# A change to a kernel

A Trainium2 kernel in raw Bass. Each change is traced through the code before it is run; then its result is given, and at the end why.

## The inputs

From the reference program:

~~~python
kernel_name = 'mk_xattn_ffn_d1_seqx_r2_6088c4'
~~~

The reference program's inputs, by name, type and shape:

~~~text
x: float32 [2, 2048, 512]
ctx_1024: float32 [2, 128, 512]
mask_Bx1xSxS2_fk0: float32 [2, 1, 2048, 128]
L0_xattn_wq_w: float32 [512, 512]
L0_xattn_wq_b: float32 [512]
L0_xattn_wk_w: float32 [512, 512]
L0_xattn_wk_b: float32 [512]
L0_xattn_wv_w: float32 [512, 512]
L0_xattn_wv_b: float32 [512]
L0_xattn_wo_w: float32 [512, 512]
L0_xattn_wo_b: float32 [512]
L0_ffn_w_freq_real: float32 [512, 512]
L0_ffn_w_freq_imag: float32 [512, 512]
L0_ffn_bias: float32 [512]
~~~

## The kernel

This version passes the check below. Parts that the changes do not touch are left out, as marked.

~~~python
from contextlib import ExitStack
import concourse.bass as bass
from concourse import mybir
ALU = mybir.AluOpType
ACT = mybir.ActivationFunctionType
AX = mybir.AxisListType
F32 = mybir.dt.float32
F32R = mybir.dt.float32r
F16 = mybir.dt.float16
D = 512
NB = 2
S = 2048
KEYS = 128
CH = 256
NC = NB * S // CH
NS = 4 * NC
V0, V1 = 2, NS + 16
NEG = 1e9
MASK_SCALE = 1e-9 / 32.0 ** 0.5 / 8.0
EPS = 1e-5
NX = 7
NM = 4
NT = 2
NZ = 3
NO = 8
SQ = 8.0
SO = 16.0
# ... lines 28 to 71 left out
def stats_slot(c, t):
    return 3 + t if c == 4 else 4 * (c - 4) + 2 + t
def small_slot(c):
    return 2 if c == 3 else 4 * (c - 3)
def hi_slot(c):
    return 3 if c == 3 else 5 if c == 4 else 4 * (c - 3)
def lo_slot(c):
    return 3 if c == 3 else 4 * (c - 3) + 2
def bo_slot(c):
    return c + 5 if c < 5 else 4 * (c - 3) + 3
def build(nc, x, xt, ctx_in, mask, wq, bq, wk, bk, wv, bv, wo, bo, lparts, tables, bf, eye, sums, pick, out):
    fills, front, slots = plan()
    at = {f: n for n, f in enumerate(fills)}
    with ExitStack() as stack:
        def sem(name):
            return stack.enter_context(nc.semaphore(name))
        base = 16512
        top = nc.sbuf_usable_end
        stack.enter_context(nc.sbuf_tensor("arena", [128, (top - base) // 4 - 16], F32))
        pos = [base]
        def sb(name, shape, dt, where=None):
            n = 2 if dt == F16 else 4
            for s in shape[1:]:
                n *= s
            n = (n + 31) // 32 * 32
            a = pos[0] if where is None else where
            if where is None:
                pos[0] += n
            assert a + n <= top, (name, a + n, top)
            return nc.alloc_sbuf_tensor_at(name, shape, dt, offset=a), a
        xs, _ = sb("xs", [128, NX, 2, D], F32)
        xtr, _ = sb("xtr", [128, NT, 4, CH], F32)
        xth, _ = sb("xth", [128, 2, 4, CH], F16)
        xtl, _ = sb("xtl", [128, 2, 4, CH], F16)
        srow, _ = sb("srow", [128, 2, CH], F16)
        wz, _ = sb("wz", [128, D], F16)
        stok, _ = sb("stok", [128, 2, 2, 128], F32)
        wqh, _ = sb("wqh", [128, 4, D], F16)
        wql, _ = sb("wql", [128, 4, D], F16)
        woh, _ = sb("woh", [128, 4, D], F16)
        wol, _ = sb("wol", [128, 4, D], F16)
        qh, _ = sb("qh", [128, 2, 4, CH], F16)
        ql, _ = sb("ql", [128, 2, 4, CH], F16)
        qs0, a_qs = sb("qs0", [128, 4, 4, CH], F16)
        qs1, _ = sb("qs1", [128, 4, 4, CH], F16)
        qs = [qs0, qs1]
        ks, _ = sb("ks", [128, 4, 4, NB, KEYS], F16)
        vs, _ = sb("vs", [128, NB, D], F32)
        ident, _ = sb("ident", [128, 128], F32)
        ms, _ = sb("ms", [128, NM, 2, KEYS], F32)
        zs, _ = sb("zs", [128, NZ, 2, 4, KEYS], F32)
        pt, a_pt = sb("pt", [128, 2, 4, CH], F32)
        rec, a_rec = sb("rec", [128, 2, CH], F32)
        rzb, _ = sb("rzb", [128, 2, 8, 32], F32)
# ... lines 126 to 128 left out
        x1, a_x1 = sb("x1", [128, NO, D], F32)
        x1nh, _ = sb("x1nh", [128, 2, D], F16)
        x1nl, _ = sb("x1nl", [128, 2, D], F16)
        x1h, _ = sb("x1h", [128, 2, 4, 128], F16)
        x1l, _ = sb("x1l", [128, 2, 4, 128], F16)
        mh, _ = sb("mh", [128, 4, D], F16)
        ml, _ = sb("ml", [128, 4, D], F16)
        assert pos[0] == a_x1 + 32768
        tb, _ = sb("tb", [128, 4, D // 2], F32)
        od, _ = sb("od", [128, 2, D // 2], F32)
        mf, _ = sb("mf", [128, D], F32)
        bob, _ = sb("bob", [128, D], F32)
        bfb, _ = sb("bfb", [128, D], F32)
        selh, _ = sb("selh", [128, 128], F16)
        selb, _ = sb("selb", [128, 128], F32)
        bkc, _ = sb("bkc", [128, 4], F32)
        half, _ = sb("half", [128, 2, 2], F32)
        st1, _ = sb("st1", [128, 2, 6], F32)
        ag1, _ = sb("ag1", [128, 2, 2, 2], F32)
        ve1, _ = sb("ve1", [128, 2], F32)
        rs1, _ = sb("rs1", [128, 4, 2], F32)
        h16, _ = sb("h16", [128, 2, 2], F16)
        st2, _ = sb("st2", [128, 2, 6], F32)
        ag2, _ = sb("ag2", [128, 2, 2], F32)
        ve2, _ = sb("ve2", [128, 2], F32)
        rs2, _ = sb("rs2", [128, NO], F32)
        stu, _ = sb("stu", [128, 6], F32)
        agu, _ = sb("agu", [128, 2], F32)
        nmin, _ = sb("nmin", [128, 4, 8], F32)
        nbias, _ = sb("nbias", [128, 4, 8], F32)
        zsum, _ = sb("zsum", [128, 4, 8], F32)
        rz, _ = sb("rz", [128, 4, 8], F32)
        us, a_us = sb("us", [128, 4, D], F32)
        wvs, a_wv = sb("wvs", [128, 4, D], F32)
        wks, _ = sb("wks", [128, 4, D], F32, a_pt)
        cxs, _ = sb("cxs", [128, NB, D], F32, a_ch)
        cxt, _ = sb("cxt", [128, 4, NB, KEYS], F32, a_cl)
        kbd, _ = sb("kbd", [128, 2, 4, 4, KEYS], F16, a_qs)
        bvb, _ = sb("bvb", [128, D], F32, a_cn)
        bqb, _ = sb("bqb", [128, D], F32, a_rec)
        kh, _ = sb("kh", [128, 4, NB, KEYS], F16)
        kl, _ = sb("kl", [128, 4, NB, KEYS], F16)
        lp, _ = sb("lp", [128, 16, 512], F32, a_x1)
        wqs, _ = sb("wqs", [128, 4, D], F32, a_us)
        wos, _ = sb("wos", [128, 4, D], F32, a_wv)
        bank = [stack.enter_context(nc.psum_tensor(f"bank{i}", [128, 512], F32)) for i in range(8)]
        A, PB, CX, G = bank[0:2], bank[2:4], bank[4], bank[5:8]
        d_x = [sem(f"d_x{i}") for i in range(NX)]
        d_m = [sem(f"d_m{i}") for i in range(NM)]
        d_q = [sem(f"d_q{i}") for i in range(2)]
        d_o = [sem(f"d_o{i}") for i in range(NO)]
        d_eye, d_cx, d_wv, d_wo, d_bb = (sem(f"d_{n}") for n in ("eye", "cx", "wv", "wo", "bb"))
# ... lines 181 to 183 left out
        d_ks, kb_hi, kb_lo, p_kz = sem("d_ks"), sem("kb_hi"), sem("kb_lo"), sem("p_kz")
        d_xt = [sem(f"d_xt{i}") for i in range(NT)]
        d_lp = [sem(f"d_lp{i}") for i in range(4)]
        d_t2 = [sem(f"d_t2{i}") for i in range(2)]
        g_done, sc_done, pt_done, pv_done = (sem(n) for n in ("g_done", "sc_done", "pt_done", "pv_done"))
        g_hi, ex_done, pt_copied, ch_done = (sem(n) for n in ("g_hi", "ex_done", "pt_copied", "ch_done"))
        w_hi, rc_done = sem("w_hi"), sem("rc_done")
        h1_done, h2_done, st_done, wz_hi = (sem(n) for n in ("h1_done", "h2_done", "st_done", "wz_hi"))
        g_free, tt_done, eq_done, mn_done = (sem(n) for n in ("g_free", "tt_done", "eq_done", "mn_done"))
        rz_done, cn_done, s1_done, a1_done, s2_done, a2_done, w_lo = (
            sem(n) for n in ("rz_done", "cn_done", "s1_done", "a1_done", "s2_done", "a2_done", "w_lo"))
        u_done, wz_lo, l0_done, m_hi, m_lo, b_zero, l2_done = (sem(n) for n in ("u_done", "wz_lo", "l0_done", "m_hi", "m_lo", "b_zero", "l2_done"))
        p_l1, p_l2, p_zero = (sem(n) for n in ("p_l1", "p_l2", "p_zero"))
        p_const, p_ms, p_nb, p_cl, p_st, p_xb, p_r2, p_x1b, p_sm, l_done, p_rz = (
            sem(n) for n in ("p_const", "p_ms", "p_nb", "p_cl", "p_st", "p_xb", "p_r2", "p_x1b", "p_sm", "l_done", "p_rz"))
        hi_count = {}
        for n, f in enumerate(fills):
            if f[0] in ("Q", "U", "M", "K", "W1"):
                hi_count[n] = len(hi_count) + 1
        def tile_of(c, t):
            return 2 * c + t
        x_d = x.rearrange("b (c t p) d -> p (b c) t d", t=2, p=128)
        m_d = mask.rearrange("b o (c t p) k -> p (b o c) t k", t=2, p=128)
        o_d = out.rearrange("b (n p) d -> p (b n) d", p=128)
        def w_view(w):
            return w.rearrange("(k p) n -> p k n", p=128)
        def stack_head(eng, c, j):
            for k, src in enumerate((qh, ql, qh)):
                eng.dma_start(qs[c % 2][32 * k:32 * k + 32, :, j, :],
                              src[32 * j:32 * j + 32, c % 2, :, :]).then_inc(d_q[c % 2], 16)
        def stack_k(eng, between):
            for k in range(3):
                if k == 2:
                    eng.wait_ge(g_free, at["K", 1] + 1)
                else:
                    eng.wait_ge(g_hi, hi_count[at["K", 1]])
                src = kl if k == 2 else kh
                for j in range(4):
                    eng.dma_start(ks[32 * k:32 * k + 32, :, j, :, :],
                                  src[32 * j:32 * j + 32, :, :, :]).then_inc(d_ks, 16)
                between[k]()
        def row(v):
            return v.rearrange("(o n) -> o n", o=1).broadcast_to([128, D])
        block = stack.enter_context(nc.Block())
        @block.sync
        def _(sp):
            def load_x(c):
                if c >= NX:
                    sp.wait_ge(g_free, at["WO", c - NX, 1] + 1)
                sp.dma_start(xs[:, c % NX], x_d[:, c]).then_inc(d_x[c % NX], 16)
            def load_xt(c):
                if c == NT:
                    sp.wait_ge(l0_done, 1)
                elif c > NT:
                    sp.wait_ge(p_l1, c - NT)
                sp.dma_start(xtr[:, c % NT], xt[:, c]).then_inc(d_xt[c % NT], 16)
            def load_mask(c):
                if c >= NM:
                    sp.wait_ge(tt_done, 2 * (4 * (c - NM) + 3) + 2)
                sp.dma_start(ms[:, c % NM], m_d[:, c]).then_inc(d_m[c % NM], 16)
            def stack_q(c):
                sp.wait_ge(g_free, at["Q", c, 3] + 1)
                if c >= 2:
                    sp.wait_ge(sc_done, 2 * (4 * (c - 2) + 3) + 2)
                for j in range(4):
                    stack_head(sp, c, j)
            def turn_x1n(c, t):
                n = tile_of(c, t)
                if c == NC - 1:
                    sp.wait_ge(l2_done, t + 1)
                else:
                    sp.wait_ge(p_l2, n + 1)
                if c >= 1:
                    sp.wait_ge(g_done, at["FF", c - 1, t] + 1)
                for src, dst in ((x1nh, x1h), (x1nl, x1l)):
                    sp.dma_start_transpose(dst[:, t], src[:, t]).then_inc(d_t2[t], 16)
            def store(c, t):
                n = tile_of(c, t)
                sp.wait_ge(g_free, at["FF", c, t] + 1)
                sp.dma_start(o_d[:, n], x1[:, n % NO, :]).then_inc(d_o[n % NO], 16)
            def load_parts(i):
                sp.dma_start(lp[:, 4 * i:4 * i + 4, :], lparts[:, 4 * i:4 * i + 4, :]).then_inc(d_lp[i], 16)
            def load_half(dst, w, i, done):
                n = slice(256 * i, 256 * i + 256)
                sp.dma_start(dst[:, :, n], w_view(w)[:, :, n]).then_inc(done[i], 16)
            load_half(wqs, wq, 0, d_wq)
            load_x(0)
            load_xt(0)
            sp.dma_start(ident[:], eye).then_inc(d_eye, 16)
            sp.dma_start(cxs[:], ctx_in.rearrange("b k d -> k b d")).then_inc(d_cx, 16)
            load_half(wks, wk, 0, d_wk)
            load_x(1)
# ... lines 276 to 281 left out
            load_xt(2)
            load_parts(1)
            load_x(3)
            sp.dma_start(wvs[:], w_view(wv)).then_inc(d_wv, 16)
            sp.dma_start(bvb[:], row(bv)).then_inc(d_bv, 16)
            load_mask(1)
            load_xt(3)
            stack_k(sp, (lambda: load_parts(2), lambda: load_parts(3),
                         lambda: sp.dma_start(tb[:], tables).then_inc(d_tb, 16)))
            load_x(4)
            stack_q(1)
            sp.dma_start(bob[:], row(bo)).then_inc(d_bb, 16)
            sp.dma_start(bfb[:], row(bf)).then_inc(d_bb, 16)
            load_mask(2)
            load_xt(4)
            for v in range(V0, V1):
                c, r = divmod(v, 4)
                if v == 3:
                    sp.wait_ge(g_done, at["V", 1] + 1)
                    sp.dma_start(wos[:], w_view(wo)).then_inc(d_wo, 16)
                if v == 5:
                    stack_q(2)
                if r == 0 and 0 <= c - 3 < NC:
                    turn_x1n(c - 3, 1)
                if r == 0 and 3 <= c + 2 < NC:
                    load_mask(c + 2)
                if r == 0 and 0 <= c - 4 < NC:
                    store(c - 4, 1)
                if r == 0 and 5 <= c + 4 < NC:
                    load_xt(c + 4)
                if r == 3 and 0 <= c - 2 < NC:
                    turn_x1n(c - 2, 0)
                if r == 3 and 5 <= c + 5 < NC:
                    load_x(c + 5)
                if r == 3 and 0 <= c - 3 < NC:
                    store(c - 3, 0)
                if r == 3 and 3 <= c + 2 < NC:
                    stack_q(c + 2)
            for i in range(NO):
                sp.wait_ge(d_o[i], 16 * len(range(i, 2 * NC, NO)))
        @block.tensor
        def _(pe):
            def split_mm(o, pairs):
                mm = []
                for (h, l), (m, n) in pairs:
                    mm += [(h, m), (h, n), (l, m)]
                for i, (a, b) in enumerate(mm):
                    last = pe.matmul(o, a, b, start=(i == 0), stop=(i == len(mm) - 1))
                return last
            def full_mm(o, pairs, first=True):
                for i, (a, b) in enumerate(pairs):
                    last = pe.matmul(o, a, b, start=(first and i == 0), stop=(i == len(pairs) - 1))
                return last
            def stat_rows(o, c):
                pe.wait_ge(p_st, c + 1)
                for t in range(2):
                    last = pe.transpose(o[:, 256 + 128 * t:384 + 128 * t], stok[:, c % 2, t], ident[:])
                return last
            def fill(n):
# ... lines 341 to 358 left out
                elif kind == "W1":
# ... lines 360 to 362 left out
                    pe.matmul(o[:, 0:256], selb[:], bqb[:, n1], start=True, stop=False)
                    pe.wait_ge(w_lo, c + 1)
                    last = full_mm(o[:, 0:256], [(selh[:], w[:, k, n1]) for w in (wqh, wql) for k in range(4)], False)
                elif kind == "ST":
                    last = stat_rows(o, c)
                elif kind == "V":
                    pe.wait_ge(d_wv, 16)
                    last = full_mm(o[:], [(cxt[:, k, c, :], wvs[:, k, :]) for k in range(4)])
                elif kind == "U":
                    pe.wait_ge(l_done, 6 if c < 2 else 12)
                    pe.wait_ge(d_tb, 16)
                    u, dt = divmod(c, 2)
                    for k in range(2):
                        pairs = []
                        for part in range(2):
                            lhs = lp[:, 4 * (2 * u + part), 256 * k + 128 * dt:256 * k + 128 * dt + 128]
# ... lines 379 to 385 left out
                elif kind == "Q":
                    pe.wait_ge(w_lo, f // 2 + 1)
                    if c == 0:
                        pe.wait_ge(l0_done, 1)
                    else:
                        pe.wait_ge(p_l1, c)
# ... lines 392 to 396 left out
                    for i, (a, b) in enumerate(mm):
                        pe.matmul(o[:, 0:256], a, b, start=(i == 0), stop=False)
                    pe.wait_ge(wz_lo, f // 2 + 1)
                    pe.wait_ge(st_done, c + 1)
                    last = pe.matmul(o[:, 0:256], wz[:, g], srow[:, c % 2], start=False, stop=True)
                    if f == 2 and 3 <= c + 1 < NC:
                        last = stat_rows(o, c + 1)
                elif kind == "WO":
                    pe.wait_ge(w_lo, 4)
                    pe.wait_ge(ch_done, 4 * c + 4)
                    pe.wait_ge(p_cl, 4 * c + 4)
                    g = slice(128 * f, 128 * f + 128)
                    last = split_mm(o[:], [((ch[:, c % 2, k, g], cl[:, c % 2, k, g]), (woh[:, k, :], wol[:, k, :]))
                                           for k in range(4)])
                elif kind == "FF":
                    pe.wait_ge(m_lo, 4)
                    pe.wait_ge(d_t2[f], 32 * (c + 1))
                    last = split_mm(o[:], [((x1h[:, f, k, :], x1l[:, f, k, :]), (mh[:, k, :], ml[:, k, :]))
                                           for k in range(4)])
                last.then_inc(g_done, 1)
            def scores(s, t):
                n = 2 * s + t
                c, g = divmod(s, 4)
                if n >= 2:
                    pe.wait_ge(tt_done, n - 1)
                if c == 0:
                    pe.wait_ge(kb_hi, 4 * (g // 2 + 1))
                    pe.wait_ge(kb_lo, 4 * (g // 2 + 1))
                    pe.wait_ge(g_free, at["Q", 0, g] + 1)
                    tok = slice(128 * t, 128 * t + 128)
                    for j in range(4):
                        last = full_mm(A[n % 2][:, 128 * j:128 * j + 128],
                                       [(qh[:, 0, g, tok], kbd[:, 0, g, j, :]), (ql[:, 0, g, tok], kbd[:, 0, g, j, :]),
                                        (qh[:, 0, g, tok], kbd[:, 1, g, j, :])])
                    last.then_inc(sc_done, 1)
                    return
                if s == 4:
                    pe.wait_ge(d_ks, 12 * 16)
                if g == 0:
                    pe.wait_ge(d_q[c % 2], 12 * 16 * ((c + 1) // 2))
                for j in range(4):
                    last = pe.matmul(A[n % 2][:, 128 * j:128 * j + 128], qs[c % 2][0:96, g, j, 128 * t:128 * t + 128],
                                     ks[0:96, g, j, c // (NC // NB), :], start=True, stop=True)
                last.then_inc(sc_done, 1)
# ... lines 441 to 467 left out
            def zeros(count):
                for i in range(count):
                    pe.matmul(CX[:, 0:256], qh[:, 1, 0, 0:128], qh[:, 1, 1, :], start=True, stop=True)
# ... lines 471 to 484 left out
        def _(act):
            def stat_copy(src, c):
                if c == 0:
                    act.wait_ge(p_zero, 3)
                return act.copy(srow[0:64, c % 2], src[0:64, 256:512])
            def hi(n):
                kind, c, *rest = fills[n]
                if kind == "ST":
                    act.wait_ge(g_done, n + 1)
                    stat_copy(G[n % 3], c).then_inc(st_done, 1)
                if n not in hi_count:
                    return
                f = rest[0] if rest else 0
                src = G[n % 3]
                act.wait_ge(g_done, n + 1)
                if kind in ("U", "M"):
                    if c >= 2 or kind == "M":
                        act.wait_ge(g_free, (at[kind, c - 2] if c >= 2 else at["U", c + 2]) + 1)
                    last = act.copy(od[:, c % 2], src[:, 256:512])
                elif kind == "K":
                    if c == 0:
                        act.wait_ge(d_b, 16)
                    for i in range(2):
                        g = 2 * c + i
                        last = act.activation(kh[:, g].rearrange("p b k -> p (b k)"), src[:, 256 * i:256 * i + 256],
                                              ACT.Identity, bias=bkc[:, g:g + 1])
                elif kind == "W1":
                    last = act.copy(wz[:, 256 * c:256 * c + 256], src[:, 0:256])
                elif kind == "Q":
                    if f == 2 and 3 <= c + 1 < NC:
                        stat_copy(src, c + 1).then_inc(st_done, 1)
                    if f == 0 and c == 2:
                        act.wait_ge(sc_done, 8)
                    if f == 0 and c >= 3:
                        act.wait_ge(d_q[c % 2], 12 * 16 * ((c - 1) // 2))
                    last = act.copy(qh[:, c % 2, f, :], src[:, 0:256])
                last.then_inc(g_hi, 1)
            def high_m(c):
                act.wait_ge(g_free, at["M", c] + 1)
                act.activation(mh[:, c, :], mf[:], ACT.Identity, scale=SO / D).then_inc(m_hi, 1)
            def split_hi(c):
                act.wait_ge(d_xt[c % NT], 16 * (c // NT + 1))
                if c >= 2:
                    act.wait_ge(g_done, at["Q", c - 2, 3] + 1)
                act.copy(xth[:, c % 2], xtr[:, c % NT]).then_inc(h1_done, 1)
            def norm_hi2(c, t):
                n = tile_of(c, t)
                act.wait_ge(g_free, at["WO", c, t] + 1)
                if c >= 1:
                    act.wait_ge(d_t2[t], 32 * c)
                act.copy(x1nh[:, t], x1[:, n % NO, :]).then_inc(h2_done, 1)
            def exps(s, t):
                if t == 0:
                    act.wait_ge(p_nb, s + 1)
                for j in range(4):
                    z = zs[:, s % NZ, t, j, :]
                    i = 4 * t + j
                    last = act.activation(z, z, ACT.Exp, bias=nbias[:, s % 4, i:i + 1], scale=-NEG,
                                          accum_out=zsum[:, s % 4, i:i + 1])
                if t == 1:
                    last.then_inc(ex_done, 1)
            def copy_pt(s, f):
                act.wait_ge(pt_done, 2 * s + f + 1)
                if f == 0 and s >= 2:
                    act.wait_ge(pv_done, s - 1)
                act.copy(pt[:, s % 2, 2 * f:2 * f + 2, :], PB[f][:]).then_inc(pt_copied, 1)
            def copy_rec(s):
                act.wait_ge(pv_done, s + 1)
                act.copy(rec[:, s % 2, :], CX[:, 256:512]).then_inc(rc_done, 1)
            def ctx_hi(s):
                c, g = divmod(s, 4)
                act.wait_ge(cn_done, s + 1)
                if g == 0 and c >= 2:
                    act.wait_ge(g_done, at["WO", c - 2, 1] + 1)
                act.copy(ch[:, c % 2, g, :], cn[:, s % 2, :]).then_inc(ch_done, 1)
            act.dma_start(bkc[:], bk).then_inc(d_b, 16)
            act.dma_start(selh[:], sums).then_inc(d_sel, 16)
            act.dma_start(selb[:], pick).then_inc(d_sel, 16)
            act.wait_ge(b_zero, 1)
            act.dma_start(bqb[0:1, :], bq.rearrange("(o n) -> o n", o=1)).then_inc(d_sel, 16)
            def high_q(i):
                n = slice(256 * i, 256 * i + 256)
                act.wait_ge(d_wq[i], 16)
                act.activation(wqh[:, :, n], wqs[:, :, n], ACT.Identity, scale=SQ).then_inc(w_hi, 1)
            high_q(0)
            split_hi(0)
            hi(at["W1", 0])
            high_q(1)
            hi(at["K", 0])
            hi(at["ST", 0])
            hi(at["Q", 0, 0])
            hi(at["Q", 0, 1])
            split_hi(1)
            hi(at["W1", 1])
            hi(at["Q", 0, 2])
            exps(0, 0)
            hi(at["K", 1])
# ... lines 582 to 588 left out
            exps(1, 1)
            hi(at["Q", 1, 2])
            hi(at["Q", 1, 3])
            for v in range(V0, V1):
                c, r = divmod(v, 4)
                held, mids = slots[v][1:]
                if v == 5:
                    act.wait_ge(d_wo, 16)
                    act.activation(woh[:], wos[:], ACT.Identity, scale=SO).then_inc(w_hi, 1)
                if 0 <= v - 4 < NS:
                    copy_rec(v - 4)
                if 2 <= v - 1 < NS:
                    exps(v - 1, 0)
                if 0 <= v - 2 < NS:
                    copy_pt(v - 2, 0)
                    copy_pt(v - 2, 1)
                if 2 <= v - 1 < NS:
                    exps(v - 1, 1)
                if 0 <= v - 4 < NS:
                    ctx_hi(v - 4)
                if 0 <= v - 9 < 4:
                    high_m(v - 9)
                for n in held + mids:
# ... lines 612 to 620 left out
        def _(dve):
            def lo(n):
                kind, c, *rest = fills[n]
                f = rest[0] if rest else 0
                src = G[n % 3]
                if n in hi_count:
                    dve.wait_ge(g_hi, hi_count[n])
                elif kind == "ST":
                    dve.wait_ge(st_done, c + 1)
                else:
                    dve.wait_ge(g_done, n + 1)
                if kind == "CT":
                    last = dve.tensor_copy(cxt[:, :, c], src[:].rearrange("p (k n) -> p k n", k=4))
                elif kind == "V":
                    dve.wait_ge(d_bv, 16)
                    last = dve.tensor_tensor(vs[:, c, :], src[:], bvb[:], ALU.add)
                elif kind == "U":
                    dve.bn_stats(stu[:], src[:, 0:256]).then_inc(u_done, 1)
                    dve.wait_ge(u_done, 2 * c + 1)
                    dve.bn_aggr(agu[:], stu[:]).then_inc(u_done, 1)
                    dve.wait_ge(u_done, 2 * c + 2)
                    for i, o in enumerate((ALU.add, ALU.subtract)):
                        last = dve.scalar_tensor_tensor(out=us[:, c, 256 * i:256 * i + 256], in0=src[:, 0:256],
                                                        scalar=agu[:, 0:1], in1=od[:, c % 2], op0=ALU.subtract, op1=o)
                elif kind == "M":
                    if c >= 1:
                        dve.wait_ge(m_lo, c)
                    for i, o in enumerate((ALU.add, ALU.subtract)):
                        last = dve.tensor_tensor(mf[:, 256 * i:256 * i + 256], src[:, 0:256], od[:, c % 2], o)
                elif kind == "K":
                    for i in range(2):
                        g = 2 * c + i
                        last = dve.scalar_tensor_tensor(
                            out=kl[:, g].rearrange("p b k -> p (b k)"), in0=src[:, 256 * i:256 * i + 256],
                            scalar=bkc[:, g:g + 1], in1=kh[:, g].rearrange("p b k -> p (b k)"),
                            op0=ALU.add, op1=ALU.subtract)
                elif kind == "W1":
                    z = wz[32:64, 256 * c:256 * c + 256]
                    dve.tensor_tensor(z, src[32:64, 0:256], z, ALU.subtract).then_inc(wz_lo, 1)
                    dve.wait_ge(wz_lo, c + 1)
                    dve.engine_nop().then_inc(g_free, 1)
                    return
                elif kind == "ST":
                    dve.engine_nop().then_inc(g_free, 1)
                    return
                elif kind == "Q":
                    last = dve.tensor_tensor(ql[:, c % 2, f, :], src[:, 0:256], qh[:, c % 2, f, :], ALU.subtract)
                elif kind == "WO":
                    n1 = tile_of(c, f)
                    dve.wait_ge(p_xb, n1 + 1)
                    if n1 >= NO:
                        dve.wait_ge(d_o[n1 % NO], 16 * (n1 // NO))
                    last = dve.scalar_tensor_tensor(out=x1[:, n1 % NO, :], in0=src[:], scalar=1.0 / SO,
                                                    in1=xs[:, c % NX, f, :], op0=ALU.mult, op1=ALU.add)
                elif kind == "FF":
                    n1 = tile_of(c, f)
                    dve.wait_ge(p_x1b, n1 + 1)
                    last = dve.scalar_tensor_tensor(out=x1[:, n1 % NO, :], in0=src[:], scalar=rs2[:, n1 % NO:n1 % NO + 1],
                                                    in1=x1[:, n1 % NO, :], op0=ALU.mult, op1=ALU.add)
                last.then_inc(g_free, 1)
            def low_m(c):
                dve.wait_ge(m_hi, c + 1)
                dve.scalar_tensor_tensor(out=ml[:, c, :], in0=mf[:], scalar=SO / D, in1=mh[:, c, :],
                                         op0=ALU.mult, op1=ALU.subtract).then_inc(m_lo, 1)
            def mask_mul(s, t):
                n = 2 * s + t
                c = s // 4
                dve.wait_ge(sc_done, n + 1)
                dve.wait_ge(p_ms, c + 1)
                if t == 0 and s >= NZ:
                    dve.wait_ge(pt_done, 2 * (s - NZ) + 2)
                dve.tensor_tensor(zs[:, s % NZ, t], A[n % 2][:].rearrange("p (h k) -> p h k", h=4),
                                  ms[:, c % NM, t, :].unsqueeze(1).broadcast_to([128, 4, KEYS]),
                                  ALU.mult).then_inc(tt_done, 1)
            def zero_to_neg(s):
                z = zs[:, s % NZ].rearrange("p t h k -> p (t h k)")
                dve.wait_ge(tt_done, 2 * s + 2)
                dve.scalar_tensor_tensor(out=z, in0=z, scalar=0.0, in1=z, op0=ALU.is_equal,
                                         op1=ALU.subtract).then_inc(eq_done, 1)
            def least(s):
                dve.wait_ge(eq_done, s + 1)
                dve.tensor_reduce(nmin[:, s % 4, :], zs[:, s % NZ].rearrange("p t h k -> p (t h) k"),
                                  AX.X, ALU.min).then_inc(mn_done, 1)
            def recip(s):
                dve.wait_ge(ex_done, s + 1)
                dve.reciprocal(rz[:, s % 4, :], zsum[:, s % 4, :]).then_inc(rz_done, 1)
            def ctx_norm(s):
                dve.wait_ge(rc_done, s + 1)
                if s >= 2:
                    dve.wait_ge(p_cl, s - 1)
                dve.tensor_tensor(cn[:, s % 2, :], CX[:, 0:256], rec[:, s % 2, :], ALU.mult).then_inc(cn_done, 1)
            def split_lo0():
                dve.wait_ge(h1_done, 1)
                dve.tensor_tensor(xtl[:, 0], xtr[:, 0], xth[:, 0], ALU.subtract).then_inc(l0_done, 1)
            def stats1(c, t):
                n = tile_of(c, t)
                if t == 0:
                    dve.wait_ge(d_x[c % NX], 16 * (c // NX + 1))
                    if c >= 2:
                        dve.wait_ge(p_st, c - 1)
                if n >= 2:
                    dve.wait_ge(a1_done, n - 1)
                dve.bn_stats(st1[:, t, :], xs[:, c % NX, t, :]).then_inc(s1_done, 1)
            def mean1(c, t):
                n = tile_of(c, t)
                dve.wait_ge(s1_done, n + 1)
                dve.bn_aggr(ag1[:, c % 2, t, :], st1[:, t, :]).then_inc(a1_done, 1)
            def fold(n):
                q, i = divmod(n, 3)
                o1, o2 = ((ALU.add, ALU.add), (ALU.subtract, ALU.add),
                          (ALU.add, ALU.subtract), (ALU.subtract, ALU.subtract))[q]
                a, b, o = ((0, 1, o1), (2, 3, o1), (0, 2, o2))[i]
                if i == 0:
                    dve.wait_ge(d_lp[q], 16)
                if i == 2:
                    dve.wait_ge(l_done, n)
                a, b = 4 * q + a, 4 * q + b
                dve.tensor_tensor(lp[:, a, :], lp[:, a, :], lp[:, b, :], o).then_inc(l_done, 1)
            def last_lo2(t):
                n = tile_of(NC - 1, t)
                dve.wait_ge(h2_done, n + 1)
                dve.tensor_tensor(x1nl[:, t], x1[:, n % NO, :], x1nh[:, t], ALU.subtract).then_inc(l2_done, 1)
            def moments(c):
                for stats in (stats1, mean1):
                    for t in range(2):
                        stats(c, t)
            def spread_k(h):
                dve.wait_ge(p_kz, 1)
                dve.wait_ge(g_free, at["K", h] + 1)
                for j in range(4):
                    q = slice(32 * j, 32 * j + 32)
                    dve.tensor_copy(kbd[q, 1, 2 * h:2 * h + 2, j, :], kl[q, 2 * h:2 * h + 2, 0, :]).then_inc(kb_lo, 1)
            def stats2(c, t):
                n = tile_of(c, t)
                dve.wait_ge(g_free, at["WO", c, t] + 1)
                if n >= 2:
                    dve.wait_ge(p_r2, n - 1)
                dve.bn_stats(st2[:, t, :], x1[:, n % NO, :]).then_inc(s2_done, 1)
            def mean2(c, t):
                n = tile_of(c, t)
                dve.wait_ge(s2_done, n + 1)
                dve.bn_aggr(ag2[:, t, :], st2[:, t, :]).then_inc(a2_done, 1)
            def low_q(i):
                n = slice(256 * i, 256 * i + 256)
                dve.wait_ge(w_hi, i + 1)
                dve.scalar_tensor_tensor(out=wql[:, :, n], in0=wqs[:, :, n], scalar=SQ, in1=wqh[:, :, n],
                                         op0=ALU.mult, op1=ALU.subtract).then_inc(w_lo, 1)
            dve.memset(bqb[:], 0.0).then_inc(b_zero, 1)
            low_q(0)
            moments(0)
            lo(at["W1", 0])
            lo(at["CT", 0])
            lo(at["CT", 1])
            split_lo0()
            low_q(1)
            moments(1)
            lo(at["K", 0])
            spread_k(0)
            lo(at["ST", 0])
            lo(at["Q", 0, 0])
            lo(at["Q", 0, 1])
            mask_mul(0, 0)
            mask_mul(0, 1)
            lo(at["W1", 1])
            zero_to_neg(0)
            least(0)
            lo(at["Q", 0, 2])
            moments(2)
# ... lines 789 to 795 left out
            lo(at["ST", 1])
            moments(3)
            lo(at["Q", 1, 0])
            lo(at["Q", 1, 1])
            lo(at["Q", 1, 2])
            lo(at["Q", 1, 3])
            for n in range(3):
                fold(n)
            for v in range(V0, V1):
                c, r = divmod(v, 4)
                held, mids = slots[v][1:]
                if 0 <= v < NS:
                    mask_mul(v, 0)
                    mask_mul(v, 1)
# ... lines 810 to 827 left out
                if 0 <= v - 2 < NS:
                    recip(v - 2)
                for _, mean, *ct in tasks:
                    mean(*ct)
                if c - 2 == NC - 1 and r < 2:
                    last_lo2(r)
                if v in (2, 3, 4):
                    for n in range(3 * v - 3, 3 * v):
                        fold(n)
                if v in (6, 7):
                    k = slice(2 * (v - 6), 2 * (v - 6) + 2)
                    dve.wait_ge(w_hi, 3)
                    dve.scalar_tensor_tensor(out=wol[:, k], in0=wos[:, k], scalar=SO, in1=woh[:, k],
                                             op0=ALU.mult, op1=ALU.subtract).then_inc(w_lo, 1)
        @block.gpsimd
        def _(pool):
            small = [0]
            def step(ins):
                small[0] += 1
                ins.then_inc(p_sm, 1)
                pool.wait_ge(p_sm, small[0])
            def stat_cols(c):
                pool.wait_ge(a1_done, 2 * c + 2)
                a = ag1[:, c % 2]
                step(pool.tensor_scalar(ve1[:], a[:, :, 1], EPS, None, ALU.add))
                if c >= 4:
                    pool.wait_ge(p_ms, c - 3)
                pool.tensor_tensor(rs1[:, c % 4], ve1[:], half[:, 0], ALU.pow)
                step(pool.tensor_tensor(a[:, :, 1], ve1[:], half[:, 1], ALU.pow))
                step(pool.tensor_copy(h16[:], a))
                if c >= 2:
                    pool.wait_ge(st_done, c - 1)
                z = stok[:, c % 2, :, 0:64].rearrange("p t (u w) -> p t u w", u=2)[:, :, :, 0:2]
                step(pool.tensor_copy(z, h16[:].unsqueeze(2).broadcast_to([128, 2, 2, 2])))
                pool.tensor_tensor(stok[:, c % 2, :, 2:4], a, h16[:], ALU.subtract).then_inc(p_st, 1)
            def split_lo(c):
                pool.wait_ge(h1_done, c + 1)
                pool.tensor_tensor(xtl[:, c % 2], xtr[:, c % NT], xth[:, c % 2], ALU.subtract).then_inc(p_l1, 1)
            def add_bo(c, t):
                if c == 0 and t == 0:
                    pool.wait_ge(d_bb, 2 * 16)
                pool.wait_ge(a1_done, 2 * c + t + 1)
                z = xs[:, c % NX, t, :]
                pool.tensor_tensor(z, z, bob[:], ALU.add).then_inc(p_xb, 1)
            def rstd2(c, t):
                n = tile_of(c, t)
                pool.wait_ge(a2_done, n + 1)
                step(pool.tensor_scalar(ve2[:, t:t + 1], ag2[:, t, 1:2], EPS, SO * SO, ALU.add, ALU.mult))
                if n >= NO:
                    pool.wait_ge(g_free, at["FF", (n - NO) // 2, t] + 1)
                pool.tensor_tensor(rs2[:, n % NO:n % NO + 1], ve2[:, t:t + 1], half[:, 0, 0:1], ALU.pow).then_inc(p_r2, 1)
            def norm_lo2(c, t):
                n = tile_of(c, t)
                pool.wait_ge(h2_done, n + 1)
                pool.tensor_tensor(x1nl[:, t], x1[:, n % NO, :], x1nh[:, t], ALU.subtract).then_inc(p_l2, 1)
# ... lines 883 to 892 left out
            def scale_mask(c):
                pool.wait_ge(d_m[c % NM], 16 * (c // NM + 1))
                pool.wait_ge(p_st, c + 1)
                for t in range(2):
                    z = ms[:, c % NM, t]
                    last = pool.tensor_scalar(z, z, rs1[:, c % 4, t:t + 1], MASK_SCALE, ALU.mult, ALU.mult)
                last.then_inc(p_ms, 1)
            def bias(s):
                pool.wait_ge(mn_done, s + 1)
                if s >= 4:
                    pool.wait_ge(ex_done, s - 3)
                pool.tensor_scalar(nbias[:, s % 4, :], nmin[:, s % 4, :], NEG, None, ALU.mult).then_inc(p_nb, 1)
            def spread(s):
                pool.wait_ge(rz_done, s + 1)
                if s >= 2:
                    pool.wait_ge(pv_done, s - 1)
                pool.tensor_copy(rzb[:, s % 2], rz[:, s % 4, :].unsqueeze(2).broadcast_to([128, 8, 32])).then_inc(p_rz, 1)
            def ctx_lo(s):
                c, g = divmod(s, 4)
                pool.wait_ge(ch_done, s + 1)
                pool.tensor_tensor(cl[:, c % 2, g, :], cn[:, s % 2, :], ch[:, c % 2, g, :],
                                   ALU.subtract).then_inc(p_cl, 1)
            def spread_k(h):
                pool.wait_ge(g_hi, hi_count[at["K", h]])
                for j in range(4):
                    q = slice(32 * j, 32 * j + 32)
                    pool.tensor_copy(kbd[q, 0, 2 * h:2 * h + 2, j, :],
                                     kh[q, 2 * h:2 * h + 2, 0, :]).then_inc(kb_hi, 1)
                    pool.wait_ge(kb_hi, 4 * h + j + 1)
# ... lines 922 to 930 left out
            stat_cols(0)
            scale_mask(0)
            pool.wait_ge(p_ms, 1)
            spread_k(0)
            stat_cols(1)
            split_lo(1)
            bias(0)
            spread_k(1)
            bias(1)
            scale_mask(1)
            stat_cols(2)
            split_lo(2)
            for v in range(V0, V1):
                c, r = divmod(v, 4)
                if 0 <= v - 3 < NS:
                    spread(v - 3)
                for a in range(5, NC):
                    if small_slot(a) == v:
                        stat_cols(a)
# ... lines 950 to 970 left out
                        add_bo(a, 1)
                if r == 0 and 2 <= c + 1 < NC:
                    scale_mask(c + 1)
                for a in range(3, NC):
                    if lo_slot(a) == v:
                        split_lo(a)
def frequencies():
    import numpy as np
    return np.concatenate([np.arange(0, D // 2, 2), np.arange(1, D // 2, 2)])
def host_layout(wr, wi):
    import numpy as np
    n = D // 2
    k = frequencies()
    p, q = k, (D - k) % D
    z = np.zeros((n, n), wr.dtype)
    def four(m):
        return [m[np.ix_(p, p)].copy(), m[np.ix_(q, p)].copy(), m[np.ix_(p, q)].copy(), m[np.ix_(q, q)].copy()]
# ... lines 988 to 1001 left out
def select_rows():
    import numpy as np
    sums, pick = np.zeros((128, 128), np.float16), np.zeros((128, 128), np.float32)
    sums[:, [0, 2, 32]] = -1.0
    pick[0, [1, 3, 33]] = SQ
    return sums, pick
def dft_tables():
    import numpy as np
    n = D // 2
    kj = np.outer(frequencies(), np.arange(n)) % D
    c, s = np.cos(2 * np.pi * kj / D), np.sin(2 * np.pi * kj / D)
    c[0] = 0.5
    s[0] = 1.0 - 2.0 * (np.arange(n) % 2)
    t = np.concatenate([c, s]).astype(np.float32).reshape(4, 128, n).transpose(1, 0, 2)
    return np.ascontiguousarray(t)
def kernel(x, ctx_1024, mask_Bx1xSxS2_fk0, L0_xattn_wq_w, L0_xattn_wq_b, L0_xattn_wk_w, L0_xattn_wk_b,
# ... lines 1018 to 1033 left out
    args = [nc.dram_tensor(n, a.shape, mybir.dt.from_np(a.dtype), kind="ExternalInput").ap()
            for n, a in arrays.items()]
    args.append(nc.dram_tensor("out_0", (NB, S, D), F32, kind="ExternalOutput").ap())
# ... lines 1037 to 1040 left out
~~~

## The check

Each version is built for the chip and then run in the instruction-level simulator with its race detector on. The run must end, and the outputs must be finite and agree with the reference within bounds. A version can fail by a data race, a semaphore race, a deadlock, NaN or inf, wrong values, a read of memory that it has not written, or a refusal by the build. The simulator fills memory that was never written with NaN and refuses most reads of bytes that still belong to an earlier tile. The race detector takes semaphore waits and drains, with what follows from them, as order. Queue order serves between TensorE's matmuls and transposes, except in the row-tile case below; on another engine it does not order a compute instruction's write after an earlier compute instruction's read, whatever the distance. It also counts as data races, when nothing orders them, two engines on one PSUM bank and 32-partition quadrant, reads included; two matmuls from different row tiles of one tiling mode into one bank and quadrant; and two Pool instructions in which different Q7 cores both read or both write the same 16 partitions, the cores being counted from each operand's start partition. A wait on an engine's compute instruction covers its earlier compute instructions. Most reads of SBUF or PSUM bytes last written under another tensor's name are refused, padding included.

## Change 1, to the kernel above

~~~diff
--- before.py
+++ after.py
@@ -101,8 +101,8 @@
             return nc.alloc_sbuf_tensor_at(name, shape, dt, offset=a), a
         xs, _ = sb("xs", [128, NX, 2, D], F32)
         xtr, _ = sb("xtr", [128, NT, 4, CH], F32)
-        xth, _ = sb("xth", [128, 2, 4, CH], F16)
-        xtl, _ = sb("xtl", [128, 2, 4, CH], F16)
+        xth, a_xth = sb("xth", [128, 2, 4, CH], F16)
+        xtl, a_xtl = sb("xtl", [128, 2, 4, CH], F16)
         srow, _ = sb("srow", [128, 2, CH], F16)
         wz, _ = sb("wz", [128, D], F16)
         stok, _ = sb("stok", [128, 2, 2, 128], F32)
@@ -160,6 +160,8 @@
         rz, _ = sb("rz", [128, 4, 8], F32)
         us, a_us = sb("us", [128, 4, D], F32)
         wvs, a_wv = sb("wvs", [128, 4, D], F32)
+        lasth, _ = sb("lasth", [128, 2, 4, 128], F16, a_xth)
+        lastl, _ = sb("lastl", [128, 2, 4, 128], F16, a_xtl)
         wks, _ = sb("wks", [128, 4, D], F32, a_pt)
         cxs, _ = sb("cxs", [128, NB, D], F32, a_ch)
         cxt, _ = sb("cxt", [128, 4, NB, KEYS], F32, a_cl)
@@ -170,7 +172,7 @@
         kl, _ = sb("kl", [128, 4, NB, KEYS], F16)
         lp, _ = sb("lp", [128, 16, 512], F32, a_x1)
         wqs, _ = sb("wqs", [128, 4, D], F32, a_us)
-        wos, _ = sb("wos", [128, 4, D], F32, a_wv)
+        wos, _ = sb("wos", [128, 4, D], F32, a_us)
         bank = [stack.enter_context(nc.psum_tensor(f"bank{i}", [128, 512], F32)) for i in range(8)]
         A, PB, CX, G = bank[0:2], bank[2:4], bank[4], bank[5:8]
         d_x = [sem(f"d_x{i}") for i in range(NX)]
@@ -187,12 +189,12 @@
         d_t2 = [sem(f"d_t2{i}") for i in range(2)]
         g_done, sc_done, pt_done, pv_done = (sem(n) for n in ("g_done", "sc_done", "pt_done", "pv_done"))
         g_hi, ex_done, pt_copied, ch_done = (sem(n) for n in ("g_hi", "ex_done", "pt_copied", "ch_done"))
-        w_hi, rc_done = sem("w_hi"), sem("rc_done")
+        w_hi, w_sc, rc_done = sem("w_hi"), sem("w_sc"), sem("rc_done")
         h1_done, h2_done, st_done, wz_hi = (sem(n) for n in ("h1_done", "h2_done", "st_done", "wz_hi"))
         g_free, tt_done, eq_done, mn_done = (sem(n) for n in ("g_free", "tt_done", "eq_done", "mn_done"))
         rz_done, cn_done, s1_done, a1_done, s2_done, a2_done, w_lo = (
             sem(n) for n in ("rz_done", "cn_done", "s1_done", "a1_done", "s2_done", "a2_done", "w_lo"))
-        u_done, wz_lo, l0_done, m_hi, m_lo, b_zero, l2_done = (sem(n) for n in ("u_done", "wz_lo", "l0_done", "m_hi", "m_lo", "b_zero", "l2_done"))
+        u_done, wz_lo, l0_done, m_hi, m_lo, b_zero, l2_done, l_hi, o_lo = (sem(n) for n in ("u_done", "wz_lo", "l0_done", "m_hi", "m_lo", "b_zero", "l2_done", "l_hi", "o_lo"))
         p_l1, p_l2, p_zero = (sem(n) for n in ("p_l1", "p_l2", "p_zero"))
         p_const, p_ms, p_nb, p_cl, p_st, p_xb, p_r2, p_x1b, p_sm, l_done, p_rz = (
             sem(n) for n in ("p_const", "p_ms", "p_nb", "p_cl", "p_st", "p_xb", "p_r2", "p_x1b", "p_sm", "l_done", "p_rz"))
@@ -251,8 +253,10 @@
                 n = tile_of(c, t)
                 if c == NC - 1:
                     sp.wait_ge(l2_done, t + 1)
-                else:
-                    sp.wait_ge(p_l2, n + 1)
+                    sp.wait_ge(g_done, at["Q", c, 3] + 1)
+                    sp.dma_start_transpose(lastl[:, t], x1nl[:, t]).then_inc(d_t2[t], 16)
+                    return
+                sp.wait_ge(p_l2, n + 1)
                 if c >= 1:
                     sp.wait_ge(g_done, at["FF", c - 1, t] + 1)
                 for src, dst in ((x1nh, x1h), (x1nl, x1l)):
@@ -285,6 +289,8 @@
             sp.dma_start(wvs[:], w_view(wv)).then_inc(d_wv, 16)
             sp.dma_start(bvb[:], row(bv)).then_inc(d_bv, 16)
             load_mask(1)
+            sp.wait_ge(w_lo, 2)
+            sp.dma_start(wos[:], w_view(wo)).then_inc(d_wo, 16)
             load_xt(3)
             stack_k(sp, (lambda: load_parts(2), lambda: load_parts(3),
                          lambda: sp.dma_start(tb[:], tables).then_inc(d_tb, 16)))
@@ -296,12 +302,9 @@
             load_xt(4)
             for v in range(V0, V1):
                 c, r = divmod(v, 4)
-                if v == 3:
-                    sp.wait_ge(g_done, at["V", 1] + 1)
-                    sp.dma_start(wos[:], w_view(wo)).then_inc(d_wo, 16)
                 if v == 5:
                     stack_q(2)
-                if r == 0 and 0 <= c - 3 < NC:
+                if r == 0 and 0 <= c - 3 < NC - 1:
                     turn_x1n(c - 3, 1)
                 if r == 0 and 3 <= c + 2 < NC:
                     load_mask(c + 2)
@@ -309,8 +312,10 @@
                     store(c - 4, 1)
                 if r == 0 and 5 <= c + 4 < NC:
                     load_xt(c + 4)
-                if r == 3 and 0 <= c - 2 < NC:
+                if r == 3 and 0 <= c - 2 < NC - 1:
                     turn_x1n(c - 2, 0)
+                if r in (1, 2) and c - 2 == NC - 1:
+                    turn_x1n(c - 2, r - 1)
                 if r == 3 and 5 <= c + 5 < NC:
                     load_x(c + 5)
                 if r == 3 and 0 <= c - 3 < NC:
@@ -369,7 +374,7 @@
                     pe.wait_ge(d_wv, 16)
                     last = full_mm(o[:], [(cxt[:, k, c, :], wvs[:, k, :]) for k in range(4)])
                 elif kind == "U":
-                    pe.wait_ge(l_done, 6 if c < 2 else 12)
+                    pe.wait_ge(l_done if c < 2 else l_hi, 6)
                     pe.wait_ge(d_tb, 16)
                     u, dt = divmod(c, 2)
                     for k in range(2):
@@ -402,7 +407,7 @@
                     if f == 2 and 3 <= c + 1 < NC:
                         last = stat_rows(o, c + 1)
                 elif kind == "WO":
-                    pe.wait_ge(w_lo, 4)
+                    pe.wait_ge(o_lo, 2)
                     pe.wait_ge(ch_done, 4 * c + 4)
                     pe.wait_ge(p_cl, 4 * c + 4)
                     g = slice(128 * f, 128 * f + 128)
@@ -411,7 +416,8 @@
                 elif kind == "FF":
                     pe.wait_ge(m_lo, 4)
                     pe.wait_ge(d_t2[f], 32 * (c + 1))
-                    last = split_mm(o[:], [((x1h[:, f, k, :], x1l[:, f, k, :]), (mh[:, k, :], ml[:, k, :]))
+                    h, l = (lasth, lastl) if c == NC - 1 else (x1h, x1l)
+                    last = split_mm(o[:], [((h[:, f, k, :], l[:, f, k, :]), (mh[:, k, :], ml[:, k, :]))
                                            for k in range(4)])
                 last.then_inc(g_done, 1)
             def scores(s, t):
@@ -533,6 +539,10 @@
                 if c >= 1:
                     act.wait_ge(d_t2[t], 32 * c)
                 act.copy(x1nh[:, t], x1[:, n % NO, :]).then_inc(h2_done, 1)
+                if c == NC - 1:
+                    act.wait_ge(h2_done, n + 1)
+                    act.wait_ge(g_done, at["Q", c, 3] + 1)
+                    act.dma_start_transpose(lasth[:, t], x1nh[:, t]).then_inc(d_t2[t], 16)
             def exps(s, t):
                 if t == 0:
                     act.wait_ge(p_nb, s + 1)
@@ -569,9 +579,9 @@
             high_q(0)
             split_hi(0)
             hi(at["W1", 0])
-            high_q(1)
             hi(at["K", 0])
             hi(at["ST", 0])
+            high_q(1)
             hi(at["Q", 0, 0])
             hi(at["Q", 0, 1])
             split_hi(1)
@@ -592,9 +602,6 @@
             for v in range(V0, V1):
                 c, r = divmod(v, 4)
                 held, mids = slots[v][1:]
-                if v == 5:
-                    act.wait_ge(d_wo, 16)
-                    act.activation(woh[:], wos[:], ACT.Identity, scale=SO).then_inc(w_hi, 1)
                 if 0 <= v - 4 < NS:
                     copy_rec(v - 4)
                 if 2 <= v - 1 < NS:
@@ -602,6 +609,11 @@
                 if 0 <= v - 2 < NS:
                     copy_pt(v - 2, 0)
                     copy_pt(v - 2, 1)
+                if v == 2:
+                    act.wait_ge(d_wo, 16)
+                    act.activation(wos[:], wos[:], ACT.Identity, scale=SO).then_inc(w_sc, 1)
+                    act.wait_ge(w_sc, 1)
+                    act.copy(woh[:], wos[:]).then_inc(w_hi, 1)
                 if 2 <= v - 1 < NS:
                     exps(v - 1, 1)
                 if 0 <= v - 4 < NS:
@@ -635,6 +647,7 @@
                     dve.wait_ge(d_bv, 16)
                     last = dve.tensor_tensor(vs[:, c, :], src[:], bvb[:], ALU.add)
                 elif kind == "U":
+                    dve.wait_ge(o_lo, 2)
                     dve.bn_stats(stu[:], src[:, 0:256]).then_inc(u_done, 1)
                     dve.wait_ge(u_done, 2 * c + 1)
                     dve.bn_aggr(agu[:], stu[:]).then_inc(u_done, 1)
@@ -733,9 +746,9 @@
                 if i == 0:
                     dve.wait_ge(d_lp[q], 16)
                 if i == 2:
-                    dve.wait_ge(l_done, n)
+                    dve.wait_ge(l_hi, n - 6)
                 a, b = 4 * q + a, 4 * q + b
-                dve.tensor_tensor(lp[:, a, :], lp[:, a, :], lp[:, b, :], o).then_inc(l_done, 1)
+                dve.tensor_tensor(lp[:, a, :], lp[:, a, :], lp[:, b, :], o).then_inc(l_hi, 1)
             def last_lo2(t):
                 n = tile_of(NC - 1, t)
                 dve.wait_ge(h2_done, n + 1)
@@ -772,13 +785,13 @@
             lo(at["CT", 0])
             lo(at["CT", 1])
             split_lo0()
-            low_q(1)
             moments(1)
             lo(at["K", 0])
             spread_k(0)
             lo(at["ST", 0])
             lo(at["Q", 0, 0])
             lo(at["Q", 0, 1])
+            low_q(1)
             mask_mul(0, 0)
             mask_mul(0, 1)
             lo(at["W1", 1])
@@ -799,8 +812,6 @@
             lo(at["Q", 1, 1])
             lo(at["Q", 1, 2])
             lo(at["Q", 1, 3])
-            for n in range(3):
-                fold(n)
             for v in range(V0, V1):
                 c, r = divmod(v, 4)
                 held, mids = slots[v][1:]
@@ -831,14 +842,9 @@
                     mean(*ct)
                 if c - 2 == NC - 1 and r < 2:
                     last_lo2(r)
-                if v in (2, 3, 4):
+                if v in (3, 4):
                     for n in range(3 * v - 3, 3 * v):
                         fold(n)
-                if v in (6, 7):
-                    k = slice(2 * (v - 6), 2 * (v - 6) + 2)
-                    dve.wait_ge(w_hi, 3)
-                    dve.scalar_tensor_tensor(out=wol[:, k], in0=wos[:, k], scalar=SO, in1=woh[:, k],
-                                             op0=ALU.mult, op1=ALU.subtract).then_inc(w_lo, 1)
         @block.gpsimd
         def _(pool):
             small = [0]
@@ -912,6 +918,26 @@
                 pool.wait_ge(ch_done, s + 1)
                 pool.tensor_tensor(cl[:, c % 2, g, :], cn[:, s % 2, :], ch[:, c % 2, g, :],
                                    ALU.subtract).then_inc(p_cl, 1)
+            def fold(n):
+                q, i = divmod(n, 3)
+                o1, o2 = ((ALU.add, ALU.add), (ALU.subtract, ALU.add),
+                          (ALU.add, ALU.subtract), (ALU.subtract, ALU.subtract))[q]
+                a, b, o = ((0, 1, o1), (2, 3, o1), (0, 2, o2))[i]
+                if i == 0:
+                    pool.wait_ge(d_lp[q], 16)
+                if i == 2:
+                    pool.wait_ge(l_done, n)
+                a, b = 4 * q + a, 4 * q + b
+                pool.tensor_tensor(lp[:, a, :], lp[:, a, :], lp[:, b, :], o).then_inc(l_done, 1)
+            def last_lo2(t):
+                n = tile_of(NC - 1, t)
+                pool.wait_ge(h2_done, n + 1)
+                pool.tensor_tensor(x1nl[:, t], x1[:, n % NO, :], x1nh[:, t], ALU.subtract).then_inc(l2_done, 1)
+            def low_o():
+                pool.wait_ge(w_hi, 3)
+                for i in range(2):
+                    k = slice(2 * i, 2 * i + 2)
+                    pool.tensor_tensor(wol[:, k], wos[:, k], woh[:, k], ALU.subtract).then_inc(o_lo, 1)
             def spread_k(h):
                 pool.wait_ge(g_hi, hi_count[at["K", h]])
                 for j in range(4):
@@ -934,12 +960,19 @@
             spread_k(0)
             stat_cols(1)
             split_lo(1)
+            fold(0)
+            fold(1)
             bias(0)
+            fold(2)
+            fold(3)
+            pool.wait_ge(l_done, 4)
             spread_k(1)
             bias(1)
             scale_mask(1)
             stat_cols(2)
             split_lo(2)
+            fold(4)
+            fold(5)
             for v in range(V0, V1):
                 c, r = divmod(v, 4)
                 if 0 <= v - 3 < NS:
@@ -974,6 +1007,8 @@
                 for a in range(3, NC):
                     if lo_slot(a) == v:
                         split_lo(a)
+                if v == 3:
+                    low_o()
 def frequencies():
     import numpy as np
     return np.concatenate([np.arange(0, D // 2, 2), np.arange(1, D // 2, 2)])
~~~

### Trace

1. The diff, hunk by hunk.
- `xth`/`xtl` addresses are kept. `lasth`/`lastl` [128,2,4,128] F16 are placed over them. `wos` moves from `a_wv` to `a_us`.
- New semaphores are `w_sc`, `l_hi` and `o_lo`.
- `turn_x1n` for c = 15 issues one transpose into `lastl` on SP. ACT issues the other into `lasth` from `norm_hi2`. The SP slots of the last chunk become v = 69 and 70.
- The `wos` load moves ahead of `load_xt(3)`, behind `w_lo` 2; the old load at v = 3 and its wait on `g_done` of V,1 go.
- PE: U waits on `l_done` or `l_hi`, WO on `o_lo`, and FF picks `lasth, lastl` at c = 15.
- ACT: `high_q(1)` is later; the `wos` scaling goes to v = 2, in place, then a copy to `woh`.
- DVE: lo(U) waits `o_lo` 2; `low_q(1)` is later; folds 0–5 and the low part of wo leave.
- Pool: folds 0–5, `low_o`, and a `last_lo2` definition.

2. Overlay size and writers. `xth` holds 2 × 2048 bytes per partition; `lasth` takes 2 × 4 × 128 × 2 = 2048 bytes, which is exactly slot 0. Slot 0 was last used by chunk 14. Its writer is `split_hi(14)` and its readers are Pool `split_lo(14)` and PE Q,14. Both transposes wait `g_done` at Q,15,3. PE reached that after Q,14, which waited `p_l1` 14, so Pool's read of `xth` and write of `xtl` are behind it. No `split_hi` follows chunk 15. FF reads the bytes only after both transposes have written them under the new names.

3. Counts of `d_t2[t]`. Chunks 0–14 give 32 each, 480 in all. Can the c = 15 increments meet FF,14's wait for 480? ACT's issue follows `act.wait_ge(d_t2[t], 32 * c)` = 480. SP's follows `l2_done`, which follows `h2_done` n+1, which ACT posts after that same wait. Neither can arrive before 480. FF,15 waits 512, which needs both. No early count is possible.

4. Sources of the last transposes. `norm_hi2` adds `act.wait_ge(h2_done, n + 1)` (31, then 32) before its DMA reads `x1nh`. DVE's `last_lo2` writes `x1nl` after `h2_done` n+1, hence after the chunk 14 transposes have read it. The DVE call is kept in the loop; the Pool function of that name has no printed call, and a printed call would not be needed.

5. Two transposing streams. ACT's `lasth` and SP's `lastl` may be in flight together, since `l2_done` does not cover ACT's DMA. The Trainium skill's DMA page states that DMA transposes issued from SP and ACT in flight together silently corrupt both destinations on the chip. The check's rules name data, semaphore and PSUM conflicts, and these two DMAs touch disjoint bytes. It is a genuine hardware hazard, and whether the simulator models it is not shown. It stays as the main doubt.

6. SP order at the tail. v = 67 runs turn(14,0); v = 68 runs turn(14,1) and store(13,1); v = 69 waits `l2_done` 1 and v = 70 waits 2. `l2_done` 1 needs `norm_hi2(15,0)`, which needs `d_t2[0]` 480 from v = 67; the second needs `d_t2[1]` from v = 68. WO,15 needs stores of n = 22 and 23, long issued. No need points forward on SP.

7. `wos` over `wqs`. `w_lo` now ends at 2. `low_q(1)` follows `high_q(1)` through `w_hi` 2, so `sp.wait_ge(w_lo, 2)` covers ACT's and DVE's reads of both halves of `wqs`. Does SP starve what leads to `low_q(1)`? DVE has ahead of it K,0, ST,0, Q,0,0 and Q,0,1. Q with f < 2 waits only `w_lo` 1. The printed inputs for these (`wqs` half 0, `ident`, `wks` half 0, `cxs`, x 0 and 1, xt 0) are issued earlier on SP; `load_xt(2)` waits `l0_done`, which DVE posts before K,0. W1,1 needs `w_lo` 2 and comes after Q,0,1 in the ACT and DVE orders. Lines 276–281 and `fill`'s order are left out.

8. `wos` to `us`. ACT scales in place, waits `w_sc` 1, copies to `woh` and posts `w_hi` 3. Pool's `low_o` waits `w_hi` 3 and posts `o_lo` twice. The scale of 16 is a power of two, so the split is the same arithmetic. lo(U) waits `o_lo` 2 before it writes `us`, which covers Pool's reads and, through `w_hi`, ACT's. WO's `o_lo` 2 covers `wol` and `woh`. Dropping the V,1 wait is sound, as `wvs` no longer shares bytes with `wos`.

9. Can lo(U) at `o_lo` 2 hang? Pool reaches `low_o` at the end of v = 3. Formerly folds 3–5 ran at the end of DVE's v = 2, and the left-out DVE lines 810–827 precede them, so a U result there at v = 2 could not have worked. If U came early in v = 3 and a Pool `bias` of v = 3 needed a later DVE `least`, a cycle would arise. `plan` and the Pool lines are left out; M, needed by `high_m` from v = 9, leaves room for U later. No printed cycle exists.

10. Folds. Pool runs n = 0..5 on `lp` 0–7; fold 2 waits `l_done` 2 and fold 5 waits 5. U with c < 2 reads `lp` 0 and 4 after 6. DVE runs 6–8 at v = 3 and 9–11 at v = 4; n = 8 waits `l_hi` 2, n = 11 waits 5. U with c ≥ 2 reads `lp` 8 and 12 after `l_hi` 6. `load_parts(0)` is not printed; `load_parts(1)` precedes the new `w_lo` wait. Later `x1` writes over `lp` follow Pool through U's PE wait, `g_done` and DVE's lo(U).

11. Pool cores. `spread_k(1)` starts at partitions 32j, so its cores differ from those of a 128-partition fold. `pool.wait_ge(l_done, 4)` stands after fold(3) and covers `bias(0)` and all earlier Pool work; inside, each copy waits `kb_hi`, also after the last. Fold and `low_o` operands are in SBUF, legal for Pool.

12. Weighing. No certain fault is met in the printed lines. The riskiest new access is the write of `lasth`/`lastl` over chunk 14's operands, closed by the `g_done` wait at Q,15,3. What remains is the overlap of the SP and ACT transposes and the unseen slot of U against `o_lo`. The forecast is a pass, with the transpose overlap as the likeliest way to be wrong.

Verdict before the run: it passes the check (chance of passing: 73 in 100).

### Result

The version failed with a data race.

~~~text
RaceCondition: Serialization hazard (transpose DMA then transpose DMA): the earlier instruction completes at semaphore $145 >= 480 and engine Activation has only waited for $145 >= 448 when the current instruction issues; two descriptor streams (different issuing engines or SWDGE queues) may have crossbar transposes in flight at the same time. On trn2 both complete with status ok while whole source rows can land in the wrong columns of both destinations. Make that engine wait for the value the earlier instruction completes at, its full completion count: a smaller count, or waiting only until the earlier instruction has issued, is not enough.
Earlier instruction:
I-619 :  SP DmaTransposeAnt out=[dt.float16@x1l_79_set+512:[[1024, 128], [128, 4], [1, 128]]] in=[dt.float16@x1nl_77_set+512:[[1024, 128], [1, 512]]] tile_src_rows=16 tile_src_cols=128  update:S[d_t21]+=16
Current instruction:
I-6619 : ACT DmaTransposeAnt wait:S[g_done]>=128 out=[dt.float16@lasth_108_set:[[1024, 128], [128, 4], [1, 128]]] in=[dt.float16@x1nh_76_set:[[1024, 128], [1, 512]]] tile_src_rows=16 tile_src_cols=128  update:S[d_t20]+=16
~~~

## Trying a fix

Step 5 names the hazard: transposes from SP and ACT in flight together. The message's pair is earlier: SP I-619, chunk 14's second `x1nl` half (`d_t2[1]` 480), and ACT I-6619, `lasth` for t = 0, at 448 waited. Issuing `lasth` on SP, after `h2_done`, cures both overlaps without cross-engine waits.

~~~diff
--- before.py
+++ after.py
@@ -253,6 +253,8 @@
                 n = tile_of(c, t)
                 if c == NC - 1:
+                    sp.wait_ge(h2_done, n + 1)
+                    sp.wait_ge(g_done, at["Q", c, 3] + 1)
+                    sp.dma_start_transpose(lasth[:, t], x1nh[:, t]).then_inc(d_t2[t], 16)
                     sp.wait_ge(l2_done, t + 1)
-                    sp.wait_ge(g_done, at["Q", c, 3] + 1)
                     sp.dma_start_transpose(lastl[:, t], x1nl[:, t]).then_inc(d_t2[t], 16)
                     return
@@ -540,8 +542,4 @@
                     act.wait_ge(d_t2[t], 32 * c)
                 act.copy(x1nh[:, t], x1[:, n % NO, :]).then_inc(h2_done, 1)
-                if c == NC - 1:
-                    act.wait_ge(h2_done, n + 1)
-                    act.wait_ge(g_done, at["Q", c, 3] + 1)
-                    act.dma_start_transpose(lasth[:, t], x1nh[:, t]).then_inc(d_t2[t], 16)
             def exps(s, t):
                 if t == 0:
~~~

Every printed transpose now comes from SP, so no second stream remains. `h2_done` 31 and 32 follow ACT's waits for `d_t2[t]` 480, so FF,14's counts stay safe, and two increments per t still reach 512. SP's new wait precedes `l2_done`, which already needs it, so it adds no cycle. The `g_done` wait still guards the overlay. A fault behind the first one, at FF,15 or the last stores, is the remaining risk. Chance of passing: 86 in 100.

The patched version passed the check.

The run confirms that the patched version passes; it was not run on a chip. The patch cures the fault but gives up ACT's issue of the `lasth` transposes; the overlay stays. Waits for the other stream's full counts in `norm_hi2` and `turn_x1n` might have kept it, but no run tried them. The try's words "without cross-engine waits" are false: `sp.wait_ge(h2_done, n + 1)` makes SP wait for ACT's copy. What the patch does without is waits between two transpose streams. The calls of `norm_hi2` are in left-out lines, so the try's argument from `h2_done` 31 and 32 takes their order, t = 0 before t = 1, as given. The forecast's "Every printed transpose now comes from SP" is true of DMA transposes alone: `stat_rows` uses `pe.transpose`.

## Why change 1 failed

The rule that decides the case comes from the message and from the Trainium skill's DMA page: before a second stream's first transpose issues, its engine must have waited for the full completion count of the first stream's transposes. Before the change, the printed DMA transposes formed a single stream on SP.

On a chip the results could be wrong too: the page states silent corruption of both destinations on trn2. This kernel on a chip: not run.

The trace in hindsight. Step 5 was right that the hazard is genuine, but it drew too little from it. It left the hazard as a doubt because the two DMAs "touch disjoint bytes" and the check's listed rules did not name transposes. Disjoint bytes are no defence here: the rule concerns streams, not bytes, and the race detector applies it.

Step 5 also looked only at ACT's `lasth` against SP's `lastl`. Step 3 quoted ACT's wait on `d_t2[t]` for 480 but did not ask about the other t. Step 6 itself placed turn(14,1) at v = 68, one slot before the last chunk's first SP transpose. With the calls of `norm_hi2` in tile order, which the message's 448 bears out, listing ACT's last wait on each of the two semaphores before its first transpose would have given 480 for t = 0 and 448 for t = 1, and the fault.

The pair that step 5 named was also unordered, though no run reported it. The patched version does not have it, since both transposes are on SP. Step 12 then treated the hazard that step 5 had called genuine as mere doubt, and its statement that no certain fault is met in the printed lines was false.

To carry over. When a change moves a DMA transpose to a second issuing engine, check in both directions: before either engine issues a transpose, its waits must cover the full completion count of every transpose the other engine may still have in flight, on each semaphore, even where the bytes are disjoint.
